# A change to a kernel

A Trainium2 kernel in raw Bass. Each change is traced through the code before it is run; then its result is given, and at the end why.

## The inputs

The reference program's inputs, by name, type and shape:

~~~text
x: float32 [4, 512, 512]
ctx_1024: float32 [4, 512, 256]
g_xattn: float32 [1]
g_ffn: float32 [1]
L0_xattn_in_proj_w: float32 [512, 256]
L0_xattn_conv_w: float32 [512, 4]
L0_xattn_conv_b: float32 [512]
L0_xattn_x_proj_w: float32 [48, 512]
L0_xattn_dt_proj_w: float32 [512, 16]
L0_xattn_dt_proj_b: float32 [512]
L0_xattn_A_log: float32 [512, 16]
L0_xattn_D: float32 [512]
L0_ffn_gate_w: float32 [8, 512]
L0_ffn_wd: float32 [8, 128, 512]
L0_ffn_bd: float32 [8, 128]
L0_ffn_wu: float32 [8, 512, 128]
L0_ffn_bu: float32 [8, 512]
L0_ffn_ws_d: float32 [128, 512]
L0_ffn_bs_d: float32 [128]
L0_ffn_ws_u: float32 [512, 128]
L0_ffn_bs_u: float32 [512]
~~~

## The kernel

This version passes the check below. Parts that the changes do not touch are left out, as marked.

~~~python
from contextlib import ExitStack
import concourse.bass as bass
from concourse import mybir
ALU = mybir.AluOpType
ACT = mybir.ActivationFunctionType
F32 = mybir.dt.float32
BF16 = mybir.dt.bfloat16
U32 = mybir.dt.uint32
P = 128
NB = 4
L = 512
DM = 512
DCTX = 256
KC = DCTX // P
NW = DM // P
NS = 16
PAIR = 2
NG = NS // PAIR
GB = NW * NG
R = 16
TAPS = 4
NX = 8
NE = NX + 1
NT = L // P
RING = 4
LAG = 2
LOW = 64
EPS = 1e-5
DMA = 16
PARTS = 3
NC = PARTS * NX
POOL_CONSTS = 8 + PARTS + NX
PICK_STEPS = 7
ROUTE_STEPS = 20
JOBS = {
# ... lines 36 to 48 left out
READS = {
# ... lines 50 to 59 left out
    "mix": [14.5, 15.5, 16.5, 17.5, 17.5, 18.5, 19.5, 19.5],
    "up": [22.5, 24.5, 26.5, 30.5],
}
STEPS = {
    "start_up": [18, 21, 23, 26],
    "skip": [1.5, 9.5, 17.5, 25.5],
    "conv": [3.5, 11.5, 19.5, 22.5],
    "fix": [5.5, 13.5, 21.5, 29.5],
    "shares": [11.5],
    "add": [1, 5, 7, 9, 13, 15, 17, 21, 23, 25, 29, 31],
    "share_exp": [11.5],
    "square": [5.5],
    "silu_z": [4.5, 12.5, 20.5, 28.5],
    "silu_u": [4.5, 12.5, 20.5, 23.5],
    "gelu": [13.5, 16.5, 18.5],
}
UP_SPLIT = 4
GELUS = [(0, UP_SPLIT), (UP_SPLIT, 7), (7, NE)]
PAIRS = NG // 2
def windows_before(b, c):
    return is_int(b, 0) and c > 0 or b_ffn(b) and (b_scan(b) or c == 0)
def takes_part(b, name, k):
    if name == "y":
        return windows_before(b, k)
    if name in ("dt", "fix"):
        return (b_scan(b) or k == NW - 1) and not is_int(b, NB) and not (is_int(b, NB - 1) and k == NW - 1)
    if name == "add":
        return windows_before(b, k // (PAIRS - 1)) if k % (PAIRS - 1) == 0 else b_scan(b)
    if name in ("skip", "silu_z"):
        return b_scan(b)
    if name in ("in_proj", "x_proj", "conv", "silu_u"):
        return b_prep(b)
    return b_ffn(b)
def due(b, time, *tables):
    return [(name, k) for table in tables for name in table for k, t in enumerate(table[name])
            if t == time and takes_part(b, name, k)]
def is_int(b, value):
    return isinstance(b, int) and b == value
def b_prep(b):
    return not (isinstance(b, int) and b >= NB - 1)
def b_ffn(b):
    return not (isinstance(b, int) and b <= 0)
def b_scan(b):
    return not (isinstance(b, int) and (b < 0 or b == NB))
def jobs_of_body(b):
    return [job for slot in range(GB) for job in due(b, slot, JOBS)]
BEFORE_FIRST = len(jobs_of_body(-1))
BEFORE_FULL = BEFORE_FIRST + len(jobs_of_body(0))
PER_FULL = len(jobs_of_body(1))
WORK_BANKS = 3
assert PER_FULL % WORK_BANKS == 0, PER_FULL
ORDER = {b: jobs_of_body(b) for b in range(-1, NB + 1)}
BEFORE = {-1: 0, 0: BEFORE_FIRST, NB: BEFORE_FULL + (NB - 2) * PER_FULL + len(ORDER[NB - 1])}
BEFORE.update({b: BEFORE_FULL + (b - 1) * PER_FULL for b in range(1, NB)})
def work(b, name, k=0):
    if isinstance(b, int):
        j = BEFORE[b] + ORDER[b].index((name, k))
        return j % WORK_BANKS, j // WORK_BANKS + 1
    j = BEFORE_FULL - PER_FULL + ORDER[1].index((name, k))
    return j % WORK_BANKS, b * (PER_FULL // WORK_BANKS) + (j // WORK_BANKS + 1)
def mamba_moe_kernel(nc, x, xT, ctxT, g_xattn, g_ffn, in_wT, conv_w, conv_b, xp_wT, dt_wT, dt_b, A_log, D,
                     gate_wT, wdT, bdT, wuT, bu, ws_dT, bs_d, ws_uT, bs_u, out):
    bc_dram = nc.dram_tensor("bc_scratch", (NB, 2 * NS, L), F32, kind="Internal").ap()
    x2_dram = nc.dram_tensor("x2_scratch", (NB, DM, L), F32, kind="Internal").ap()
    with ExitStack() as ctx:
        def sb(name, shape, dt=F32):
            return ctx.enter_context(nc.sbuf_tensor(name, shape, dt))
        def sem(name):
            return ctx.enter_context(nc.semaphore(name))
        decay = ctx.enter_context(nc.psum_tensor("decay", [P, 2, PAIR, L], F32))
        du = ctx.enter_context(nc.psum_tensor("du", [P, L], F32))
        wk = ctx.enter_context(nc.psum_tensor("wk", [P, WORK_BANKS, L], F32))
        in_w = sb("in_w", [P, KC, DM])
# ... lines 133 to 145 left out
        ident = sb("ident", [P, P])
# ... lines 147 to 151 left out
        ctx_in = sb("ctx_in", [P, KC, L])
# ... lines 153 to 160 left out
        delta = sb("delta", [P, 2, L])
        bc = sb("bc", [P, NG, 2, PAIR, L])
        z = sb("z", [P, 2, L])
        z_stat = sb("z_stat", [P, 6])
        z_mv = sb("z_mv", [P, 2])
        z_ln = sb("z_ln", [P, 4])
        ring = sb("ring", [P, RING, PAIR, L])
        pair_sum = sb("pair_sum", [P, 2, PAIR, L])
        x_res = sb("x_res", [P, L])
        x2 = sb("x2", [P, NW, L])
# ... lines 171 to 175 left out
        rstd_col = sb("rstd_col", [P, NT, 1])
        top = sb("top", [P, NT, NX])
        top_no = sb("top_no", [P, NT, NX], U32)
        top_f = sb("top_f", [P, NT, 2])
        share = sb("share", [P, 4, NT, 1])
        pick = sb("pick", [P, 3, NT, NX])
        part16 = sb("part16", [P, NT, NX], BF16)
        parts = sb("parts", [P, NT, PARTS, NX])
        x_out = sb("x_out", [P, 2, L])
        ssm_loaded = sem("ssm_loaded")
        ffn_loaded = sem("ffn_loaded")
        pool_consts = sem("pool_consts")
        dve_consts = sem("dve_consts")
        act_consts = sem("act_consts")
        ctx_loaded = sem("ctx_loaded")
        z_loaded = [sem(f"z_loaded{k}") for k in range(2)]
        res_loaded = sem("res_loaded")
        u_copied = sem("u_copied")
        xdbl_stored = sem("xdbl_stored")
        b_loaded = [sem(f"b_loaded{k}") for k in range(NG)]
        c_loaded = [sem(f"c_loaded{k}") for k in range(NG)]
        x2_stored = sem("x2_stored")
        x2_loaded = [sem(f"x2_loaded{k}") for k in range(2)]
        out_stored = [sem(f"out_stored{k}") for k in range(2)]
        filled = [sem(f"filled{k}") for k in range(WORK_BANKS)]
        drained = [sem(f"drained{k}") for k in range(WORK_BANKS)]
        u_ready = sem("u_ready")
        softplus = sem("softplus")
        sp_fix = sem("sp_fix")
# ... lines 205 to 209 left out
        scanned = sem("scanned")
        weighted = sem("weighted")
        skipped = sem("skipped")
        paired = sem("paired")
        pair_added = sem("pair_added")
        conv_step = sem("conv_step")
# ... lines 216 to 218 left out
        gated = sem("gated")
        x2_ready = sem("x2_ready")
        squared = sem("squared")
        rstd_ready = sem("rstd_ready")
        route_step = sem("route_step")
        route_exp = sem("route_exp")
        gelu_done = sem("gelu_done")
        passed = sem("passed")
        block = ctx.enter_context(nc.Block())
        N_SSM = 9
        N_FFN = 9 + PARTS
        def wait(eng, s, value):
            if not isinstance(value, int) or value > 0:
                eng.wait_ge(s, value)
        def wait_filled(eng, b, name, k=0):
            bank, n = work(b, name, k)
            eng.wait_ge(filled[bank], n)
            return bank
        def wait_drained(eng, b, name, k=0):
            bank, n = work(b, name, k)
            eng.wait_ge(drained[bank], n)
        def apart(eng):
            eng.sem_inc(passed, 1)
        def u_place(c):
            return NW if c == NW - 1 else c
        def u_there(eng, b, c):
            if c == NW - 1:
                eng.wait_ge(u_copied, DMA * (b + 1))
            else:
                eng.wait_ge(u_ready, NW * b + c + 1)
        def each_batch(eng, body):
            body(-1)
            body(0)
            with eng.Fori(1, NB - 1) as b:
                body(b)
            body(NB - 1)
            body(NB)
        @block.sync
        def _(sp):
            def load_z(bb, c):
                wait(sp, gated, NW * bb + c - 1)
                apart(sp)
                sp.dma_start(z[:, c % 2, :], x[bb, c * P:(c + 1) * P, :]).then_inc(z_loaded[c % 2], DMA)
            def load_bc(m, g):
                wait(sp, outer_ready, GB * (m - 1) + GB - NG + g + 1)
                wait(sp, weighted, GB * (m - 1) + GB - NG + g + 1)
                apart(sp)
                for k, s in ((0, b_loaded[g]), (1, c_loaded[g])):
                    rows = bc_dram[m, k * NS + PAIR * g:k * NS + PAIR * g + PAIR, :].rearrange("n l -> (n l)")
                    sp.dma_start(bc[:, g, k].rearrange("p n l -> p (n l)"),
                                 rows.rearrange("(o f) -> o f", o=1).broadcast_to([P, PAIR * L])).then_inc(s, DMA)
            def reload_x2(m, d):
                wait(sp, x2_stored, DMA * (m + 1))
                wait(sp, out_stored[d % 2], DMA * (2 * m + d // 2))
                apart(sp)
                sp.dma_start(x_out[:, d % 2, :], x2_dram[m, d * P:(d + 1) * P, :]).then_inc(x2_loaded[d % 2], DMA)
            def store_out(b, m, d):
                wait_drained(sp, b, "up", d)
                apart(sp)
                sp.dma_start(out[m, d * P:(d + 1) * P, :], x_out[:, d % 2, :]).then_inc(out_stored[d % 2], DMA)
            sp.dma_start(ctx_in[:], ctxT[0].rearrange("(k p) l -> p k l", p=P)).then_inc(ctx_loaded, DMA)
            sp.dma_start(in_w[:], in_wT.rearrange("(k p) e -> p k e", p=P)).then_inc(ssm_loaded, DMA)
            sp.dma_start(conv_taps[:], conv_w).then_inc(ssm_loaded, DMA)
            sp.dma_start(conv_bias[:], conv_b).then_inc(ssm_loaded, DMA)
            sp.dma_start(xp_w[:], xp_wT.rearrange("(c p) k -> p c k", p=P)).then_inc(ssm_loaded, DMA)
            sp.dma_start(dt_w, dt_wT).then_inc(ssm_loaded, DMA)
            sp.dma_start(dt_bias[:], dt_b).then_inc(ssm_loaded, DMA)
            sp.dma_start(a_neg[:], A_log).then_inc(ssm_loaded, DMA)
            sp.dma_start(d_skip[:], D).then_inc(ssm_loaded, DMA)
            sp.dma_start(gates[:, 0:1], g_xattn.rearrange("(o f) -> o f", o=1).broadcast_to([P, 1])).then_inc(ssm_loaded, DMA)
            load_z(0, 0)
            sp.dma_start(gates[:, 1:2], g_ffn.rearrange("(o f) -> o f", o=1).broadcast_to([P, 1])).then_inc(ffn_loaded, DMA)
# ... lines 291 to 300 left out
            def copy_u(b):
                wait(sp, gated, NW * b)
                sp.wait_ge(u_ready, NW * (b + 1))
                apart(sp)
                sp.dma_start(u[:, NW, :], u[:, NW - 1, :]).then_inc(u_copied, DMA)
            def body(b):
                m = b - 1
                for c in range(NW):
                    if b_scan(b) and c == 1:
                        copy_u(b)
                    if b_ffn(b) and c == 3:
                        reload_x2(m, 2)
                        store_out(b, m, 1)
                        reload_x2(m, 3)
                    if b_scan(b):
                        if not (is_int(b, NB - 1) and c == NW - 1):
                            load_z(b + (c + 1) // NW, (c + 1) % NW) if c < NW - 1 else load_z(b + 1, 0)
                        wait(sp, x2_ready, NW * b + c)
                        apart(sp)
                        sp.dma_start(x_res[:], xT[b, c * P:(c + 1) * P, :]).then_inc(res_loaded, DMA)
                    if b_ffn(b) and c == 0:
                        wait(sp, x2_ready, NW * (m + 1))
                        apart(sp)
                        sp.dma_start(x2_dram[m].rearrange("(k p) l -> p k l", p=P), x2[:]).then_inc(x2_stored, DMA)
                    if b_ffn(b) and c == 1:
                        reload_x2(m, 0)
                        reload_x2(m, 1)
                    if b_ffn(b) and c == 2:
                        store_out(b, m, 0)
                    if b_prep(b) and c == 3:
                        wait_drained(sp, b, "x_proj")
                        apart(sp)
                        sp.dma_start(bc_dram[b + 1], x_dbl[R:R + 2 * NS, :]).then_inc(xdbl_stored, DMA)
                        sp.wait_ge(xdbl_stored, DMA * (b + 2))
                        for g in range(NG):
                            load_bc(b + 1, g)
                            if b_ffn(b) and g == 3:
                                store_out(b, m, 2)
                            if b_ffn(b) and g == 6:
                                store_out(b, m, 3)
                    elif b_ffn(b) and c == 3:
                        store_out(b, m, 2)
                        store_out(b, m, 3)
            each_batch(sp, body)
            for k in range(2):
                sp.wait_ge(out_stored[k], DMA * 2 * NB)
        @block.gpsimd
        def _(pool):
            made = [0]
            def link(ins):
                made[0] += 1
                ins.then_inc(pool_consts, 1)
                pool.wait_ge(pool_consts, made[0])
            link(nc.gpsimd.memset(ident[:], 0.0))
            link(nc.gpsimd.affine_select(out=ident[:], in_=ident[:], compare_op=ALU.not_equal, fill=1.0, base=0,
                                         pattern=[[-1, P]], channel_multiplier=1))
            link(nc.gpsimd.memset(combT, 1.0))
# ... lines 358 to 363 left out
            for k in range(NX):
                link(nc.gpsimd.memset(expert_no[:, k:k + 1], float(k)))
            assert made[0] == POOL_CONSTS
            def softplus_sum(w, par):
                pool.wait_ge(softplus, 3 * w + 3)
                pool.wait_ge(sp_fix, 2 * w + 2)
                nc.gpsimd.tensor_tensor(sp_l[:], sp_l[:], sp_w, ALU.add).then_inc(sp_sum, 1)
                pool.wait_ge(sp_sum, w + 1)
                nc.gpsimd.tensor_tensor(delta[:, par, :], delta[:, par, :], sp_l[:], ALU.add).then_inc(delta_ready, 1)
            def z_affine(w):
                pool.wait_ge(z_stats, 2 * w + 2)
                wait(pool, siluz_ready, w)
                nc.gpsimd.tensor_tensor(z_ln[:, 0:1], z_mv[:, 1:2], eps, ALU.add)
                nc.gpsimd.tensor_tensor(z_ln[:, 1:2], z_mv[:, 0:1], minus_one, ALU.mult).then_inc(z_scale, 1)
                pool.wait_ge(z_scale, 3 * w + 1)
                nc.gpsimd.tensor_tensor(z_ln[:, 2:3], z_ln[:, 0:1], minus_half, ALU.pow).then_inc(z_scale, 1)
                pool.wait_ge(z_scale, 3 * w + 2)
                nc.gpsimd.tensor_tensor(z_ln[:, 3:4], z_ln[:, 1:2], z_ln[:, 2:3], ALU.mult).then_inc(z_scale, 1)
            def add_to_first(b, k):
                pair = PAIRS * (NW * b + k // (PAIRS - 1)) + k % (PAIRS - 1)
                pool.wait_ge(paired, pair + (k % (PAIRS - 1) > 0))
                nc.gpsimd.tensor_tensor(pair_sum[:, 0], pair_sum[:, 0], pair_sum[:, 1], ALU.add).then_inc(pair_added, 1)
            def residual(w, c):
                pool.wait_ge(gated, w + 1)
                pool.wait_ge(res_loaded, DMA * (w + 1))
                nc.gpsimd.tensor_tensor(x2[:, c, :], x2[:, c, :], x_res[:], ALU.add).then_inc(x2_ready, 1)
            def body(b):
                for slot in range(GB):
                    c, g = slot // NG, slot % NG
                    w = NW * b + c
                    for name, k in due(b, slot, STEPS, READS):
                        if name == "add":
                            add_to_first(b, k)
                        if name == "y":
                            residual(NW * b + k - 1, (k - 1) % NW)
                    if b_scan(b):
                        i = GB * b + slot
                        if g == 1:
                            z_affine(w)
                        pool.wait_ge(scanned, i + 1)
                        if c == 0:
                            pool.wait_ge(c_loaded[g], DMA * (b + 1))
                        nc.gpsimd.tensor_tensor(ring[:, slot % RING], ring[:, slot % RING], bc[:, g, 1],
                                                ALU.mult).then_inc(weighted, 1)
                    for name, k in due(b, slot + 0.5, STEPS, READS):
                        if name == "fix":
                            softplus_sum(NW * b + k + 1, (k + 1) % 2)
            each_batch(pool, body)
        @block.scalar
        def _(act):
            act.wait_ge(ssm_loaded, DMA * N_SSM)
            nc.scalar.activation(a_neg[:], a_neg[:], ACT.Exp).then_inc(act_consts, 1)
            nc.scalar.activation(gates[:, 0:1], gates[:, 0:1], ACT.Tanh).then_inc(act_consts, 1)
            act.wait_ge(pool_consts, POOL_CONSTS)
            act.wait_ge(dve_consts, 2)
            def exps(b, c, g):
                w, i = NW * b + c, GB * b + NG * c + g
                if g == 0:
                    act.wait_ge(delta_ready, w + 1)
                wait(act, scanned, i - 1)
                for n in range(PAIR):
                    last = nc.scalar.activation(decay[:, g % 2, n, 1:L], delta[:, c % 2, 1:L], ACT.Exp,
                                                scale=a_neg[:, c, PAIR * g + n:PAIR * g + n + 1])
                last.then_inc(exp_ready, 1)
            def in_proj_out(b, c):
                bank = wait_filled(act, b, "in_proj", c)
                wait(act, conv_step, (TAPS - 1) * (NW * (b + 1) + c))
                wait(act, sp_sum, NW * b + c + 1)
                nc.scalar.activation(xpad[:, TAPS - 1:], wk[:, bank, :], ACT.Copy)
                if not is_int(b, -1):
                    if c == NW - 1:
                        act.wait_ge(u_copied, DMA * (b + 1))
                    else:
                        act.wait_ge(skipped, NW * b + c + 1)
                nc.scalar.activation(u[:, c, :], wk[:, bank, :], ACT.Identity, scale=conv_taps[:, c, TAPS - 1:TAPS],
                                     bias=conv_bias[:, c:c + 1]).then_inc(drained[bank], 1)
            def silu_u(b, c):
                act.wait_ge(conv_step, (TAPS - 1) * (NW * (b + 1) + c + 1))
                nc.scalar.activation(u[:, c, :], u[:, c, :], ACT.Silu).then_inc(u_ready, 1)
            def silu_z(b, c):
                w = NW * b + c
                act.wait_ge(z_scale, 3 * w + 3)
                nc.scalar.activation(z[:, c % 2, :], z[:, c % 2, :], ACT.Silu, scale=z_ln[:, 2:3],
                                     bias=z_ln[:, 3:4]).then_inc(siluz_ready, 1)
            def dt_softplus(b, c):
                w, cn = NW * b + c + 1, (c + 1) % NW
                bank = wait_filled(act, b, "dt", c)
                wait(act, sp_fix, 2 * w)
                wait(act, softplus, 3 * w)
                nc.scalar.activation(sp_e[:], wk[:, bank, :], ACT.Abs, bias=dt_bias[:, cn:cn + 1]).then_inc(softplus, 1)
                wait(act, du_ready, w - 1)
                wait(act, exp_ready, NG * (w - 1))
                nc.scalar.activation(delta[:, cn % 2, :], wk[:, bank, :], ACT.Relu, bias=dt_bias[:, cn:cn + 1]).then_inc(drained[bank], 1)
                act.wait_ge(softplus, 3 * w + 1)
                nc.scalar.activation(sp_e[:], sp_e[:], ACT.Exp, scale=-1.0).then_inc(softplus, 1)
                act.wait_ge(softplus, 3 * w + 2)
                wait(act, delta_ready, w)
                nc.scalar.activation(sp_l[:], sp_e[:], ACT.Ln, bias=1.0).then_inc(softplus, 1)
            def what_is_due(b, time):
                m = b - 1
                for name, k in due(b, time, READS, STEPS):
                    if name == "in_proj":
                        in_proj_out(b, k)
                    if name == "x_proj":
                        bank = wait_filled(act, b, name)
                        wait(act, xdbl_stored, DMA * (b + 1))
                        nc.scalar.activation(x_dbl, wk[0:R + 2 * NS, bank, :], ACT.Copy).then_inc(drained[bank], 1)
                    if name == "dt":
                        dt_softplus(b, k)
                    if name == "var":
                        bank = wait_filled(act, b, name)
                        nc.scalar.activation(rstd[:], wk[:, bank, :], ACT.Ln, bias=eps).then_inc(drained[bank], 1)
                        wait_drained(act, b, name)
                        nc.scalar.activation(rstd[:], rstd[:], ACT.Exp, scale=-0.5).then_inc(rstd_ready, 1)
                    if name == "comb":
                        bank = wait_filled(act, b, name)
                        nc.scalar.activation(combT[0:NC, :], wk[0:NC, bank, :], ACT.Copy)
                        nc.scalar.activation(comb_parts[:], wk[0:NC, bank, :], ACT.Copy).then_inc(drained[bank], 1)
                    if name == "share_exp":
                        act.wait_ge(route_step, ROUTE_STEPS * m + 5)
                        nc.scalar.activation(share[:, 1], share[:, 0], ACT.Exp).then_inc(route_exp, 1)
                    if name == "square":
                        wait_drained(act, b, "mean")
                        wait(act, out_stored[(NW - 1) % 2], DMA * 2 * m)
                        nc.scalar.activation(squares, xc[:], ACT.Square).then_inc(squared, 1)
                    if name == "silu_z":
                        silu_z(b, k)
                    if name == "silu_u":
                        silu_u(b, k)
                    if name == "gelu":
                        first, end = GELUS[k]
                        for j in range(max(first, end - 3), end):
                            wait_drained(act, b, "down", j)
                        for j in range(first, end):
                            last = nc.scalar.activation(h[:, j, :], h[:, j, :], ACT.Gelu, bias=b_down[:, j:j + 1])
                        last.then_inc(gelu_done, 1)
            def body(b):
                if b_prep(b) and not is_int(b, -1):
                    act.wait_ge(u_ready, NW * (b + 1))
                    apart(act)
                    nc.scalar.dma_start(ctx_in[:], ctxT[b + 1].rearrange("(k p) l -> p k l", p=P)).then_inc(ctx_loaded, DMA)
                for slot in range(GB):
                    what_is_due(b, slot)
                    if b_scan(b):
                        if slot < GB - 1:
                            exps(b, (slot + 1) // NG, (slot + 1) % NG)
                        elif not is_int(b, NB - 1):
                            exps(b + 1, 0, 0)
                    what_is_due(b, slot + 0.5)
                if is_int(b, -1):
                    exps(0, 0, 0)
                if is_int(b, 0):
                    act.wait_ge(ffn_loaded, DMA * N_FFN)
                    nc.scalar.activation(gates[:, 1:2], gates[:, 1:2], ACT.Tanh).then_inc(act_consts, 1)
            each_batch(act, body)
        @block.vector
        def _(dve):
# ... lines 521 to 524 left out
            def delta_u(b, c):
                w = NW * b + c
                dve.wait_ge(delta_ready, w + 1)
                u_there(dve, b, c)
                wait(dve, outer_ready, NG * w)
                nc.vector.tensor_tensor(du[:], delta[:, c % 2, :], u[:, u_place(c), :], ALU.mult).then_inc(du_ready, 1)
                dve.wait_ge(du_ready, w + 1)
            def group(b, c, g):
                i = GB * b + NG * c + g
                slot = (NG * c + g) % RING
                if c == 0:
                    dve.wait_ge(b_loaded[g], DMA * (b + 1))
                wait(dve, paired, (GB // 2) * b + (NG * c + g - RING) // 2 + 1)
                nc.vector.tensor_tensor(ring[:, slot], du[:, None, :].broadcast_to([P, PAIR, L]), bc[:, g, 0],
                                        ALU.mult).then_inc(outer_ready, 1)
                dve.wait_ge(outer_ready, i + 1)
                dve.wait_ge(exp_ready, i + 1)
                states = ring[:, slot].rearrange("p n l -> p (n l)")
                nc.vector.tensor_tensor_scan(states, decay[:, g % 2].rearrange("p n l -> p (n l)"), states, 0.0,
                                             ALU.mult, ALU.add).then_inc(scanned, 1)
            def skip(b, c):
                w, slot = NW * b + c, NG * c % RING
                dve.wait_ge(weighted, NG * w + 1)
                nc.vector.scalar_tensor_tensor(ring[:, slot, 0, :], u[:, u_place(c), :], d_skip[:, c:c + 1],
                                               ring[:, slot, 0, :], ALU.mult, ALU.add).then_inc(skipped, 1)
            def add_pair(b, k):
                slot, c, r = k % RING, k // NG, k // 2 % PAIRS
                if r == 0:
                    if windows_before(b, c):
                        wait_filled(dve, b, "y", c)
                elif r > 1:
                    dve.wait_ge(pair_added, (PAIRS - 1) * (NW * b + c) + r - 1)
                dve.wait_ge(weighted, GB * b + k + 2)
                if k % NG == 0:
                    dve.wait_ge(skipped, NW * b + k // NG + 1)
                nc.vector.tensor_tensor(pair_sum[:, min(r, 1)], ring[:, slot], ring[:, slot + 1], ALU.add).then_inc(paired, 1)
            def conv(b, c):
                wait_drained(dve, b, "in_proj", c)
                for k in range(TAPS - 1):
                    nc.vector.scalar_tensor_tensor(u[:, c, :], xpad[:, k:k + L], conv_taps[:, c, k:k + 1], u[:, c, :],
                                                   ALU.mult, ALU.add).then_inc(conv_step, 1)
                    if k < TAPS - 2:
                        dve.wait_ge(conv_step, (TAPS - 1) * (NW * (b + 1) + c) + k + 1)
            def stats_z(b, c):
                w = NW * b + c
                dve.wait_ge(z_loaded[c % 2], DMA * (2 * b + c // 2 + 1))
                wait(dve, z_scale, 3 * w)
                nc.vector.bn_stats(z_stat[:], z[:, c % 2, :]).then_inc(z_stats, 1)
                dve.wait_ge(z_stats, 2 * w + 1)
                apart(dve)
                nc.vector.bn_aggr(z_mv[:], z_stat[:]).then_inc(z_stats, 1)
            def gate(b, k):
                w, c = NW * b + k - 1, (k - 1) % NW
                bank = wait_filled(dve, b, "y", k)
                dve.wait_ge(siluz_ready, w + 1)
                if not is_int(b, 0) and k > 0:
                    dve.wait_ge(x2_stored, DMA * b)
                nc.vector.scalar_tensor_tensor(x2[:, c, :], wk[:, bank, :], gates[:, 0:1], z[:, c % 2, :], ALU.mult,
                                               ALU.mult).then_inc(drained[bank], 1)
                wait_drained(dve, b, "y", k)
                dve.sem_inc(gated, 1)
            def softplus_fix(b, c):
                w = NW * b + c + 1
                dve.wait_ge(softplus, 3 * w + 2)
                if b_prep(b):
                    dve.wait_ge(conv_step, (TAPS - 1) * (NW * (b + 1) + c + 1))
                nc.vector.tensor_scalar(sp_w, sp_e[:], 1.0, -1.0, ALU.add, ALU.add).then_inc(sp_fix, 1)
                dve.wait_ge(sp_fix, 2 * w + 1)
                nc.vector.scalar_tensor_tensor(sp_w, sp_w, -1.0, sp_e[:], ALU.mult, ALU.add).then_inc(sp_fix, 1)
            def centre(b):
                bank = wait_filled(dve, b, "mean")
                nc.vector.tensor_tensor(xc[:], x2[:], wk[:, bank, None, :].broadcast_to([P, NW, L]),
                                        ALU.subtract).then_inc(drained[bank], 1)
                wait_drained(dve, b, "mean")
            def down_out(b, k):
                bank = wait_filled(dve, b, "down", k)
                if k == 0:
                    dve.wait_ge(rstd_ready, b)
                nc.vector.tensor_tensor(h[:, k, :], wk[:, bank, :], rstd[:], ALU.mult).then_inc(drained[bank], 1)
            def over_experts(t):
                return t.broadcast_to([P, NT, NX])
            def linker(b, done):
                steps = [done]
                def link(ins):
                    steps[0] += 1
                    ins.then_inc(route_step, 1)
                    dve.wait_ge(route_step, ROUTE_STEPS * (b - 1) + steps[0])
                return link, steps
            def scale_out(b):
                bank = wait_filled(dve, b, "scale")
                nc.vector.tensor_copy(rstd_col[:].rearrange("p t o -> p (t o)"), wk[:, bank, 0:NT]).then_inc(drained[bank], 1)
# ... lines 616 to 653 left out
            def mix(b, k):
                m = b - 1
                bank = wait_filled(dve, b, "mix", k)
                dve.wait_ge(gelu_done, len(GELUS) * m + [k < end for _, end in GELUS].index(True) + 1)
                nc.vector.tensor_tensor(h[:, k, :], h[:, k, :], wk[:, bank, :], ALU.mult).then_inc(drained[bank], 1)
            def up_out(b, d):
                m = b - 1
                bank = wait_filled(dve, b, "up", d)
                dve.wait_ge(x2_loaded[d % 2], DMA * (2 * m + d // 2 + 1))
                nc.vector.scalar_tensor_tensor(x_out[:, d % 2, :], wk[:, bank, :], gates[:, 1:2], x_out[:, d % 2, :],
                                               ALU.mult, ALU.add).then_inc(drained[bank], 1)
            def what_is_due(b, time):
                for name, k in due(b, time, READS, STEPS):
                    if name == "y":
                        gate(b, k)
                    if name == "skip":
                        skip(b, k)
                    if name == "conv":
                        conv(b, k)
                    if name == "fix":
                        softplus_fix(b, k)
                    if name == "mean":
                        centre(b)
                    if name == "down":
                        down_out(b, k)
                    if name == "scale":
                        scale_out(b)
                    if name == "logits":
                        pick_experts(b)
                    if name == "shares":
                        shares(b)
                    if name == "mix":
                        mix(b, k)
                    if name == "up":
                        up_out(b, k)
            def body(b):
                for slot in range(GB):
                    c, g = slot // NG, slot % NG
                    what_is_due(b, slot)
                    if b_scan(b):
                        if g == 0:
                            delta_u(b, c)
                        group(b, c, g)
                        if g == 0:
                            stats_z(b, c)
                    if slot % 2 == 0:
                        k = slot - LAG
                        if k >= 0 and b_scan(b):
                            add_pair(b, k)
                        elif k < 0 and b_ffn(b):
                            add_pair(b - 1, GB + k)
                    what_is_due(b, slot + 0.5)
                if is_int(b, 0):
                    dve.wait_ge(act_consts, 3)
            dve.wait_ge(act_consts, 2)
            each_batch(dve, body)
        @block.tensor
        def _(pe):
            pe.wait_ge(ssm_loaded, DMA * N_SSM)
            pe.wait_ge(pool_consts, POOL_CONSTS)
            def job(b, name, k):
                m = b - 1
                bank, n = work(b, name, k)
                wait(pe, drained[bank], n - 1)
                o = wk[:, bank, :]
                if name == "y":
                    pe.wait_ge(pair_added, (PAIRS - 1) * (NW * b + k))
                    for j in range(PAIR):
                        last = nc.tensor.matmul(o, ident[:], pair_sum[:, 0, j, :], start=j == 0, stop=j == PAIR - 1)
                if name == "in_proj":
                    if k == 0:
                        pe.wait_ge(ctx_loaded, DMA * (b + 2))
                    for j in range(KC):
                        last = nc.tensor.matmul(o, in_w[:, j, k * P:(k + 1) * P], ctx_in[:, j, :], start=j == 0, stop=j == KC - 1)
                if name == "x_proj":
                    pe.wait_ge(u_ready, NW * (b + 2))
                    for j in range(NW):
                        last = nc.tensor.matmul(o[0:R + 2 * NS, :], xp_w[:, j, :], u[:, j, :], start=j == 0, stop=j == NW - 1)
                if name == "dt":
                    if k == NW - 1:
                        wait_drained(pe, b, "x_proj")
                    kn = (k + 1) % NW
                    last = nc.tensor.matmul(o, dt_w[:, kn * P:(kn + 1) * P], x_dbl[0:R, :], start=True, stop=True)
                if name == "mean":
                    pe.wait_ge(x2_ready, NW * b)
                    for j in range(NW):
                        last = nc.tensor.matmul(o, mean_w, x2[:, j, :], start=j == 0, stop=j == NW - 1)
                if name == "var":
                    pe.wait_ge(squared, m + 1)
                    for j in range(NW):
                        last = nc.tensor.matmul(o, mean_w, squares[:, j, :], start=j == 0, stop=j == NW - 1)
                if name == "scale":
                    pe.wait_ge(rstd_ready, m + 1)
                    for t in range(NT):
                        last = nc.tensor.matmul(o[:, t:t + 1], rstd[:, t * P:(t + 1) * P], ident[:, 0:1], start=True, stop=True)
                if name == "logits":
                    for t in range(NT):
                        for j in range(NW):
                            last = nc.tensor.matmul(o[:, t * NX:(t + 1) * NX], xc[:, j, t * P:(t + 1) * P], gate_w[:, j, :],
                                                    start=j == 0, stop=j == NW - 1)
                if name == "comb":
                    pe.wait_ge(route_step, ROUTE_STEPS * b)
                    for t in range(NT):
                        last = nc.tensor.transpose(o[0:NC, t * P:(t + 1) * P],
                                                   parts[:, t].rearrange("p i x -> p (i x)"), ident[:])
                if name == "down":
                    if k == 0:
                        wait_drained(pe, b, "mean")
                    for j in range(NW):
                        last = nc.tensor.matmul(o, w_down[:, j, k, :], xc[:, j, :], start=j == 0, stop=j == NW - 1)
                if name == "mix":
                    if k == 0:
                        wait_drained(pe, b, "comb")
                    last = nc.tensor.matmul(o, sel[:, k:k + 1].broadcast_to([NC, P]), comb_parts[:], start=True, stop=True)
                if name == "up":
                    if k == 0:
                        wait_mixed(b, bank, UP_SPLIT, NX)
                        pe.wait_ge(gelu_done, len(GELUS) * b)
                    for j in range(UP_SPLIT, NE):
                        last = nc.tensor.matmul(o, w_up[:, j, k * P:(k + 1) * P], h[:, j, :], start=False, stop=j == NE - 1)
                last.then_inc(filled[bank], 1)
            def wait_mixed(b, bank, first, end):
                last = [k for k in range(first, end) if work(b, "mix", k)[0] != bank]
                if last:
                    wait_drained(pe, b, "mix", last[-1])
            def start_up(b, k):
                bank, n = work(b, "up", k)
                wait(pe, drained[bank], n - 1)
                if k == 0:
                    wait_mixed(b, bank, 0, UP_SPLIT)
                nc.tensor.matmul(wk[:, bank, :], b_up[:, k * P:(k + 1) * P], combT, start=True, stop=False)
                for j in range(UP_SPLIT):
                    nc.tensor.matmul(wk[:, bank, :], w_up[:, j, k * P:(k + 1) * P], h[:, j, :], start=False, stop=False)
            def body(b):
                for slot in range(GB):
                    for name, k in due(b, slot, JOBS, STEPS):
                        if name == "start_up":
                            start_up(b, k)
                        elif name in JOBS:
                            job(b, name, k)
                if is_int(b, 0):
                    pe.wait_ge(ffn_loaded, DMA * N_FFN)
            each_batch(pe, body)
_INS = ['x', 'xT', 'ctxT', 'g_xattn', 'g_ffn', 'in_wT', 'conv_w', 'conv_b', 'xp_wT', 'dt_wT', 'dt_b', 'A_log', 'D',
        'gate_wT', 'wdT', 'bdT', 'wuT', 'bu', 'ws_dT', 'bs_d', 'ws_uT', 'bs_u']
def kernel(x, ctx_1024, g_xattn, g_ffn, L0_xattn_in_proj_w, L0_xattn_conv_w, L0_xattn_conv_b, L0_xattn_x_proj_w,
# ... lines 800 to 804 left out
    def by_partition(t):
        t = np.asarray(t)
        return np.swapaxes(t.reshape((NW, P) + t.shape[1:]), 0, 1)
# ... lines 808 to 819 left out
    for name in _INS:
        a = np.ascontiguousarray(laid[name])
        arrays[f"in_{name}"] = a
        args.append(nc.dram_tensor(f"in_{name}", a.shape, mybir.dt.from_np(a.dtype), kind="ExternalInput").ap())
    out = nc.dram_tensor("out_T", (NB, DM, L), F32, kind="ExternalOutput").ap()
# ... lines 825 to 828 left out
~~~

## The check

Each version is built for the chip and then run in the instruction-level simulator with its race detector on. The run must end, and the outputs must be finite and agree with the reference within bounds. A version can fail by a data race, a semaphore race, a deadlock, NaN or inf, wrong values, a read of memory that it has not written, or a refusal by the build. The simulator fills memory that was never written with NaN and refuses most reads of bytes that still belong to an earlier tile.

## Change 1, to the kernel above

~~~diff
--- before.py
+++ after.py
@@ -66,7 +66,7 @@
     "conv": [3.5, 11.5, 19.5, 22.5],
     "fix": [5.5, 13.5, 21.5, 29.5],
     "shares": [11.5],
-    "add": [1, 5, 7, 9, 13, 15, 17, 21, 23, 25, 29, 31],
+    "add": [5, 7, 13, 15, 21, 23, 29, 31],
     "share_exp": [11.5],
     "square": [5.5],
     "silu_z": [4.5, 12.5, 20.5, 28.5],
@@ -75,7 +75,7 @@
 }
 UP_SPLIT = 4
 GELUS = [(0, UP_SPLIT), (UP_SPLIT, 7), (7, NE)]
-PAIRS = NG // 2
+PAIRS = NG // 2 - 1
 def windows_before(b, c):
     return is_int(b, 0) and c > 0 or b_ffn(b) and (b_scan(b) or c == 0)
 def takes_part(b, name, k):
@@ -83,9 +83,7 @@
         return windows_before(b, k)
     if name in ("dt", "fix"):
         return (b_scan(b) or k == NW - 1) and not is_int(b, NB) and not (is_int(b, NB - 1) and k == NW - 1)
-    if name == "add":
-        return windows_before(b, k // (PAIRS - 1)) if k % (PAIRS - 1) == 0 else b_scan(b)
-    if name in ("skip", "silu_z"):
+    if name in ("skip", "silu_z", "add"):
         return b_scan(b)
     if name in ("in_proj", "x_proj", "conv", "silu_u"):
         return b_prep(b)
@@ -182,6 +180,7 @@
         part16 = sb("part16", [P, NT, NX], BF16)
         parts = sb("parts", [P, NT, PARTS, NX])
         x_out = sb("x_out", [P, 2, L])
+        in_w_loaded = sem("in_w_loaded")
         ssm_loaded = sem("ssm_loaded")
         ffn_loaded = sem("ffn_loaded")
         pool_consts = sem("pool_consts")
@@ -225,7 +224,7 @@
         gelu_done = sem("gelu_done")
         passed = sem("passed")
         block = ctx.enter_context(nc.Block())
-        N_SSM = 9
+        N_SSM = 8
         N_FFN = 9 + PARTS
         def wait(eng, s, value):
             if not isinstance(value, int) or value > 0:
@@ -269,15 +268,17 @@
                                  rows.rearrange("(o f) -> o f", o=1).broadcast_to([P, PAIR * L])).then_inc(s, DMA)
             def reload_x2(m, d):
                 wait(sp, x2_stored, DMA * (m + 1))
-                wait(sp, out_stored[d % 2], DMA * (2 * m + d // 2))
+                wait(sp, out_stored[d % 2], DMA * (2 * m + d // 2 + 1))
                 apart(sp)
                 sp.dma_start(x_out[:, d % 2, :], x2_dram[m, d * P:(d + 1) * P, :]).then_inc(x2_loaded[d % 2], DMA)
             def store_out(b, m, d):
                 wait_drained(sp, b, "up", d)
                 apart(sp)
                 sp.dma_start(out[m, d * P:(d + 1) * P, :], x_out[:, d % 2, :]).then_inc(out_stored[d % 2], DMA)
+            for k in range(2):
+                sp.sem_inc(out_stored[k], DMA)
             sp.dma_start(ctx_in[:], ctxT[0].rearrange("(k p) l -> p k l", p=P)).then_inc(ctx_loaded, DMA)
-            sp.dma_start(in_w[:], in_wT.rearrange("(k p) e -> p k e", p=P)).then_inc(ssm_loaded, DMA)
+            sp.dma_start(in_w[:], in_wT.rearrange("(k p) e -> p k e", p=P)).then_inc(in_w_loaded, DMA)
             sp.dma_start(conv_taps[:], conv_w).then_inc(ssm_loaded, DMA)
             sp.dma_start(conv_bias[:], conv_b).then_inc(ssm_loaded, DMA)
             sp.dma_start(xp_w[:], xp_wT.rearrange("(c p) k -> p c k", p=P)).then_inc(ssm_loaded, DMA)
@@ -343,7 +344,7 @@
                         store_out(b, m, 3)
             each_batch(sp, body)
             for k in range(2):
-                sp.wait_ge(out_stored[k], DMA * 2 * NB)
+                sp.wait_ge(out_stored[k], DMA * (2 * NB + 1))
         @block.gpsimd
         def _(pool):
             made = [0]
@@ -380,8 +381,8 @@
                 pool.wait_ge(z_scale, 3 * w + 2)
                 nc.gpsimd.tensor_tensor(z_ln[:, 3:4], z_ln[:, 1:2], z_ln[:, 2:3], ALU.mult).then_inc(z_scale, 1)
             def add_to_first(b, k):
-                pair = PAIRS * (NW * b + k // (PAIRS - 1)) + k % (PAIRS - 1)
-                pool.wait_ge(paired, pair + (k % (PAIRS - 1) > 0))
+                pair = PAIRS * (NW * b + k // (PAIRS - 1)) + k % (PAIRS - 1) + 1
+                pool.wait_ge(paired, pair + 1)
                 nc.gpsimd.tensor_tensor(pair_sum[:, 0], pair_sum[:, 0], pair_sum[:, 1], ALU.add).then_inc(pair_added, 1)
             def residual(w, c):
                 pool.wait_ge(gated, w + 1)
@@ -425,6 +426,10 @@
                     last = nc.scalar.activation(decay[:, g % 2, n, 1:L], delta[:, c % 2, 1:L], ACT.Exp,
                                                 scale=a_neg[:, c, PAIR * g + n:PAIR * g + n + 1])
                 last.then_inc(exp_ready, 1)
+            def load_ctx(m):
+                act.wait_ge(u_ready, NW * m)
+                apart(act)
+                nc.scalar.dma_start(ctx_in[:], ctxT[m].rearrange("(k p) l -> p k l", p=P)).then_inc(ctx_loaded, DMA)
             def in_proj_out(b, c):
                 bank = wait_filled(act, b, "in_proj", c)
                 wait(act, conv_step, (TAPS - 1) * (NW * (b + 1) + c))
@@ -484,12 +489,14 @@
                         nc.scalar.activation(share[:, 1], share[:, 0], ACT.Exp).then_inc(route_exp, 1)
                     if name == "square":
                         wait_drained(act, b, "mean")
-                        wait(act, out_stored[(NW - 1) % 2], DMA * 2 * m)
+                        wait(act, out_stored[(NW - 1) % 2], DMA * (2 * m + 1))
                         nc.scalar.activation(squares, xc[:], ACT.Square).then_inc(squared, 1)
                     if name == "silu_z":
                         silu_z(b, k)
                     if name == "silu_u":
                         silu_u(b, k)
+                        if is_int(b, -1) and k == NW - 1:
+                            load_ctx(1)
                     if name == "gelu":
                         first, end = GELUS[k]
                         for j in range(max(first, end - 3), end):
@@ -498,10 +505,8 @@
                             last = nc.scalar.activation(h[:, j, :], h[:, j, :], ACT.Gelu, bias=b_down[:, j:j + 1])
                         last.then_inc(gelu_done, 1)
             def body(b):
-                if b_prep(b) and not is_int(b, -1):
-                    act.wait_ge(u_ready, NW * (b + 1))
-                    apart(act)
-                    nc.scalar.dma_start(ctx_in[:], ctxT[b + 1].rearrange("(k p) l -> p k l", p=P)).then_inc(ctx_loaded, DMA)
+                if b_prep(b) and not is_int(b, -1) and not is_int(b, 0):
+                    load_ctx(b + 1)
                 for slot in range(GB):
                     what_is_due(b, slot)
                     if b_scan(b):
@@ -534,7 +539,12 @@
                 slot = (NG * c + g) % RING
                 if c == 0:
                     dve.wait_ge(b_loaded[g], DMA * (b + 1))
-                wait(dve, paired, (GB // 2) * b + (NG * c + g - RING) // 2 + 1)
+                if g >= RING:
+                    dve.wait_ge(paired, PAIRS * (NW * b + c) + (g - RING) // 2 + 1)
+                elif windows_before(b, c) and g >= 2 * PAIRS - RING:
+                    wait_filled(dve, b, "y", c)
+                else:
+                    wait(dve, paired, PAIRS * (NW * b + c - 1) + (g + NG - RING) // 2 + 1)
                 nc.vector.tensor_tensor(ring[:, slot], du[:, None, :].broadcast_to([P, PAIR, L]), bc[:, g, 0],
                                         ALU.mult).then_inc(outer_ready, 1)
                 dve.wait_ge(outer_ready, i + 1)
@@ -548,11 +558,8 @@
                 nc.vector.scalar_tensor_tensor(ring[:, slot, 0, :], u[:, u_place(c), :], d_skip[:, c:c + 1],
                                                ring[:, slot, 0, :], ALU.mult, ALU.add).then_inc(skipped, 1)
             def add_pair(b, k):
-                slot, c, r = k % RING, k // NG, k // 2 % PAIRS
-                if r == 0:
-                    if windows_before(b, c):
-                        wait_filled(dve, b, "y", c)
-                elif r > 1:
+                slot, c, r = k % RING, k // NG, k % NG // 2
+                if r > 1:
                     dve.wait_ge(pair_added, (PAIRS - 1) * (NW * b + c) + r - 1)
                 dve.wait_ge(weighted, GB * b + k + 2)
                 if k % NG == 0:
@@ -696,12 +703,8 @@
                         group(b, c, g)
                         if g == 0:
                             stats_z(b, c)
-                    if slot % 2 == 0:
-                        k = slot - LAG
-                        if k >= 0 and b_scan(b):
-                            add_pair(b, k)
-                        elif k < 0 and b_ffn(b):
-                            add_pair(b - 1, GB + k)
+                    if b_scan(b) and g % 2 == 0 and g > 0:
+                        add_pair(b, slot - LAG)
                     what_is_due(b, slot + 0.5)
                 if is_int(b, 0):
                     dve.wait_ge(act_consts, 3)
@@ -709,8 +712,7 @@
             each_batch(dve, body)
         @block.tensor
         def _(pe):
-            pe.wait_ge(ssm_loaded, DMA * N_SSM)
-            pe.wait_ge(pool_consts, POOL_CONSTS)
+            pe.wait_ge(in_w_loaded, DMA)
             def job(b, name, k):
                 m = b - 1
                 bank, n = work(b, name, k)
@@ -719,13 +721,21 @@
                 if name == "y":
                     pe.wait_ge(pair_added, (PAIRS - 1) * (NW * b + k))
                     for j in range(PAIR):
-                        last = nc.tensor.matmul(o, ident[:], pair_sum[:, 0, j, :], start=j == 0, stop=j == PAIR - 1)
+                        nc.tensor.matmul(o, ident[:], pair_sum[:, 0, j, :], start=j == 0, stop=False)
+                    for i in range(2 * PAIRS, NG):
+                        pe.wait_ge(weighted, NG * (NW * b + k - 1) + i + 1)
+                        for j in range(PAIR):
+                            last = nc.tensor.matmul(o, ident[:], ring[:, i % RING, j, :], start=False,
+                                                    stop=i == NG - 1 and j == PAIR - 1)
                 if name == "in_proj":
                     if k == 0:
                         pe.wait_ge(ctx_loaded, DMA * (b + 2))
                     for j in range(KC):
                         last = nc.tensor.matmul(o, in_w[:, j, k * P:(k + 1) * P], ctx_in[:, j, :], start=j == 0, stop=j == KC - 1)
                 if name == "x_proj":
+                    if is_int(b, -1):
+                        pe.wait_ge(ssm_loaded, DMA * N_SSM)
+                        pe.wait_ge(pool_consts, POOL_CONSTS)
                     pe.wait_ge(u_ready, NW * (b + 2))
                     for j in range(NW):
                         last = nc.tensor.matmul(o[0:R + 2 * NS, :], xp_w[:, j, :], u[:, j, :], start=j == 0, stop=j == NW - 1)
~~~

### Trace

1. Hunks in order.
 - `STEPS["add"]` drops from 12 to 8 times, and `PAIRS` becomes 3.
 - `takes_part` treats "add" as `b_scan` only.
 - New semaphore `in_w_loaded`; `N_SSM` becomes 8.
 - `out_stored` is raised by 16 at the start, and its waits in `reload_x2`, the final wait and "square" shift by one unit.
 - `in_w`'s load signals `in_w_loaded`.
 - `add_to_first` has a new pair count.
 - `load_ctx` is new: called after the last `silu_u` of b=-1, and at the top of `body` for b=1 and b=2.
 - `group` has new ring-slot waits on `paired` or on "y" being filled.
 - `add_pair` loses its `wait_filled`, and its call moves to g = 2, 4, 6.
 - PE start waits on `in_w_loaded` only. "y" now also reads `ring` for groups 6 and 7. "x_proj" takes over the constant waits at b=-1.

2. Job tables. "add" stands in `STEPS`, not in `JOBS`, so `jobs_of_body`, `PER_FULL` and the bank numbers of `work` are unchanged. The times 5, 7, 13, 15, ... give k//2 = window and k%2 = which add, matching `PAIRS - 1` = 2. This closes.

3. Loads. `ssm_loaded` now has ctx-independent loads: conv_taps, conv_bias, xp_w, dt_w, dt_bias, a_neg, d_skip and gates 0, which is eight and matches `N_SSM`. PE's "in_proj" reads `in_w` and `ctx_in`; `in_w_loaded` ≥ 16 and `ctx_loaded` ≥ 16 cover them. Reads of `xp_w`, and later `dt_w` and `ident`, come after `x_proj` of b=-1, which waits for 8·16 and for `pool_consts`. No "y" or "dt" of b=-1 uses `ident` earlier: `windows_before(-1, ·)` is False, and "dt" k=3 waits for `x_proj` drained.

4. `out_stored`. SP does `sp.sem_inc(out_stored[k], DMA)` before any store. The first reload, m=0 d=0, waits 16·(0+0+1) = 16, which the initial increment meets. d=2 waits 32, so store d=0 must have completed fully. The last wait is 16·9: one initial increment plus eight stores per parity. Could a store's increments meet the first wait in place of the initial one? The stores are issued by SP after it, and each later reload waits for the preceding store's full count, so the Trainium skill's hazard of two DMAs in flight on one semaphore does not arise. Closed.

5. `load_ctx(1)`. It is issued after `silu_u` k=3 of b=-1 and waits `u_ready` ≥ 4. All four in_proj outputs were drained before those silus, so PE's reads of `ctx_in` are over. b=0 then waits `ctx_loaded` ≥ 32. `body(0)` no longer loads; b=1 calls `load_ctx(2)` with `u_ready` ≥ 8. The counts agree.

6. Pair arithmetic, a middle window w. `add_pair` runs at g=2 (k=0, r=0), g=4 (r=1) and g=6 (r=2): 3 increments of `paired` per window. Pool's add at g=5 waits 3w+2 (r=1 done) and at g=7 waits 3w+3 (r=2 done). r=2 waits `pair_added` ≥ 2w+1, which pool's g=5 add gives before it weights slot 5, needing only earlier scans. No cycle here.

7. Ring reuse, middle window. g=4, 5 wait 3w+1 (r=0 read slots 0, 1); g=6, 7 wait 3w+2 (r=1 read slots 2, 3). Next window: g=0, 1 wait 3(w-1) + 4//2 + 1 = 3w, that is r=2 of the previous window, which read slots 0, 1. g=2, 3 wait for "y" filled, since the matmul reads slots 2, 3 directly. Each overwrite has its reader ordered.

8. Removed wait in `add_pair` r=0. Was anything else protecting `pair_sum[:, 0]` from the "y" matmul? At g=2 `group` runs before `add_pair` on the same engine and already waits for "y" filled, so it holds. `pair_sum[:, 1]` at r=1 is covered too, as "y" waited for both pool adds.

9. "y" itself. The first matmul has start=True, the rest False, and the last (i=7, j=1) stops the group: one bank, one group. The `weighted` waits are 8(w-1)+7 and 8(w-1)+8. Operands are fp32 SBUF tiles of [128, 512], legal as `pair_sum` was.

10. First window, b=0, c=0, by hand through the branches of `group`.
 - g=0: `g >= RING` is false. `windows_before(0, 0)` is `is_int(b, 0) and c > 0`, False, or `b_ffn(0)`, False. The else branch waits 3·(0-1) + (0+8-4)//2 + 1 = -3+2+1 = 0, so `wait` emits nothing.
 - g=1: -3 + 5//2 + 1 = 0, nothing.
 - g=2: the `elif` needs `windows_before`, so it fails again and the else branch applies: -3 + (2+8-4)//2 + 1 = -3+3+1 = 1. `wait(dve, paired, 1)` is an integer above 0, so `eng.wait_ge(paired, 1)` is emitted.

11. Who can raise `paired` to 1 by then? In the printed code only `add_pair` increments it, on DVE. `body(-1)` calls none, as `b_scan(-1)` is False. In `body(0)` slots 0 and 1 call none (g=0 fails `g > 0`; g=1 is odd). At slot 2 the order is `group(b, c, g)` first, then `add_pair(b, slot - LAG)`. So the only increment stands behind the wait in the same DVE stream. The Trainium skill states that the ScalarE, VectorE and GpSimdE queues are strict FIFO; the increment cannot overtake. Lines 521 to 524 of the DVE block are left out, but nothing printed there or elsewhere seeds `paired`.

12. The old formula for comparison: (2-4)//2 + 1 = 0 at g=2, no wait. The new formula assumes four pairs' worth of slots behind a window with three, and slots 2, 3 of a previous window were meant to be covered by the `elif`, which the very first window does not enter.

13. Spread of the stall: pool waits `scanned` ≥ 3, ACT waits `scanned` or `delta_ready` further on, and PE's "y" at (0, 1) waits `pair_added` 2. None can move DVE.

14. Weighing. Nothing before b=0 slot 2 shows an unordered access, and the other hunks close. The DVE self-wait is certain on every schedule, so the forecast is a deadlock in the first window.

Verdict before the run: it deadlocks (chance of passing: 3 in 100).

### Result

The version deadlocked.

~~~text
DeadlockException: Deadlock detected!
simulate(): machine quiescent with 45 timeline(s) still parked — deadlock:
  core 0 I-114: parked on SemWait { wait: SyncWait { sync_type: semaphore, id: 156, ant_name: Some("gated"), wait_mode: sem_ge_imm, wait_value: Some(1), wait_reg: None }, receive_overhead_ns: 0 }
  core 0 I-1248: parked on SemWait { wait: SyncWait { sync_type: semaphore, id: 147, ant_name: Some("scanned"), wait_mode: sem_ge_imm, wait_value: Some(3), wait_reg: None }, receive_overhead_ns: 8 }
  core 0 I-2098: parked on SemWait { wait: SyncWait { sync_type: semaphore, id: 150, ant_name: Some("paired"), wait_mode: sem_ge_imm, wait_value: Some(1), wait_reg: None }, receive_overhead_ns: 7 }
  core 0 I-3664: parked on SemWait { wait: SyncWait { sync_type: semaphore, id: 151, ant_name: Some("pair_added"), wait_mode: sem_ge_imm, wait_value: Some(2), wait_reg: None }, receive_overhead_ns: 29 }
[cut]
~~~

## Trying a fix

Steps 10 and 11 found this: I-2098 is parked on "paired" at 1, the `group` wait at b=0, c=0, g=2. The same slip stands at g=3 there, -3 + 7//2 + 1 = 1. The `else` formula must serve only slots below `2 * PAIRS - RING`.

~~~diff
--- before.py
+++ after.py
@@ -542,6 +542,7 @@
                 if g >= RING:
                     dve.wait_ge(paired, PAIRS * (NW * b + c) + (g - RING) // 2 + 1)
-                elif windows_before(b, c) and g >= 2 * PAIRS - RING:
-                    wait_filled(dve, b, "y", c)
+                elif g >= 2 * PAIRS - RING:
+                    if windows_before(b, c):
+                        wait_filled(dve, b, "y", c)
                 else:
                     wait(dve, paired, PAIRS * (NW * b + c - 1) + (g + NG - RING) // 2 + 1)
~~~

In the first window g=2 and g=3 write ring slots nobody has used, so no wait is owed; g=0 and g=1 still compute 0. Every later window keeps the waits it had: 3w for slots 0 and 1, "y" filled for slots 2 and 3. The remaining risk is what the deadlock hid: the earlier "y" wait against left-out job times, and `out_stored` raised before its first DMA. The printed counts close, so a pass is likely. Chance of passing: 85 in 100.

The patched version passed the check.

The pass bears out that the wait at g=2 of the first window was what stopped the run; the patched version was not run on a chip. The wait at g=3 asks for the same count of 1, which `add_pair` at slot 2 raises before g=3, so that wait is not owed but would not have deadlocked by itself. The patch cures the fault: it drops only waits that no earlier reader of the ring slots calls for, and gives up no overlap and no part of the change. The other hunks passed together, so none of them is proven by a run of its own.

## Why change 1 failed

The rule that decides the case is that an engine which runs its instructions in order cannot be released by an increment of its own that stands behind the wait. It comes from the order of `group` and `add_pair` in `body`, with the Trainium skill's PSUM page stating that VectorE's queue is strict FIFO. Before the change the old formula gave 0 at g=2 and g=3, so no wait stood there. A chip would hang at the same wait (not run).

The trace in hindsight. Steps 10 and 11 decided it: the value 1 and the only increment behind it.

Step 13 agrees with the lines shown. Those lines do not name the engines, and the list is cut, so what it says of ACT is not tested.

Step 12 holds. At g=2 the term (2+8-4)//2 = 3 is the index of a fourth pair, groups 6 and 7, which `add_pair` no longer sums.

Step 11 mentioned the left-out lines 521 to 524; the message settles that they do not raise `paired` in time. The pass of the patched version bears out the closings in steps 4, 5, 7 and 8 for the simulator only.

To carry over. When branches choose a slot-reuse wait, evaluate the branch that the very first window takes, and check that the awaited count does not need an increment that the same in-order engine issues only after the wait.
